# A change to a kernel

A Trainium2 kernel in Tile. Each change is traced through the code before it is run; then its result is given, and at the end why.

## The inputs

From the reference program:

~~~python
kernel_name = 'mk_gnn_resnorm_d1_gnn_r8_220b8f'
_drawn_inputs = setup_inputs
def setup_inputs(seed: int=0):
    np.random.seed(seed)
    _w = jnp.asarray
    def _rec_inputs():
        import jax
        import jax.numpy as jnp
        _gk = jax.random.key(seed)
        x = -0.0005121 + 1.001 * jax.random.normal(jax.random.fold_in(_gk, 1), (6250, 64), jnp.float32)
        _s = jax.random.randint(jax.random.fold_in(_gk, 2), (100000,), 0, 6250, jnp.int32)
        _d = jax.random.randint(jax.random.fold_in(_gk, 3), (100000,), 0, 6250, jnp.int32)
        _loop = jnp.arange(6250, dtype=jnp.int32)
        src = jnp.concatenate([_s, _d, _loop])
        dst = jnp.concatenate([_d, _s, _loop])
        _o = jnp.argsort(dst, stable=True)
        src = src[_o]
        dst = dst[_o]
        edge_attr_64 = -8.16379e-05 + 0.999858 * jax.random.normal(jax.random.fold_in(_gk, 11), (206250, 64), jnp.float32)
        return (x, src, dst, edge_attr_64)
    x, src, dst, edge_attr_64 = _rec_inputs()
    def _L0_gnn_setup():
        import jax, jax.numpy as jnp
        import numpy as np
        N = 6250
        EG = 200000
        IN = 64
        OUT = 64
        H = 4
        D = OUT // H
        key = jax.random.key(seed)
        ks = jax.random.split(key, 12)
        s = 1.0 / np.sqrt(IN)
        return {'x': jax.random.normal(ks[0], (N, IN), jnp.float32), 'edge_attr': jax.random.normal(ks[1], (EG, IN), jnp.float32), 'edge_index': jax.random.randint(ks[2], (2, EG), 0, N, jnp.int32), 'Wq': jax.random.uniform(ks[3], (OUT, IN), jnp.float32, -s, s), 'bq': jax.random.uniform(ks[4], (OUT,), jnp.float32, -s, s), 'Wk': jax.random.uniform(ks[5], (OUT, IN), jnp.float32, -s, s), 'bk': jax.random.uniform(ks[6], (OUT,), jnp.float32, -s, s), 'We': jax.random.uniform(ks[7], (OUT, IN), jnp.float32, -s, s), 'be': jax.random.uniform(ks[8], (OUT,), jnp.float32, -s, s), 'Wv': jax.random.uniform(ks[9], (OUT, IN), jnp.float32, -s, s), 'bv': jax.random.uniform(ks[10], (OUT,), jnp.float32, -s, s)}
    _L0_gnn_all = _L0_gnn_setup()
    _L0_gnn_in = {k: v for k, v in _L0_gnn_all.items() if k in ('Wq', 'bq', 'Wk', 'bk', 'We', 'be', 'Wv', 'bv')}
    del _L0_gnn_all
    return {'x': x, 'src': src, 'dst': dst, 'edge_attr_64': edge_attr_64, 'L0_gnn_Wq': _L0_gnn_in['Wq'], 'L0_gnn_bq': _L0_gnn_in['bq'], 'L0_gnn_Wk': _L0_gnn_in['Wk'], 'L0_gnn_bk': _L0_gnn_in['bk'], 'L0_gnn_We': _L0_gnn_in['We'], 'L0_gnn_be': _L0_gnn_in['be'], 'L0_gnn_Wv': _L0_gnn_in['Wv'], 'L0_gnn_bv': _L0_gnn_in['bv']}
def setup_inputs(seed=0):
    import zlib
    import numpy as np
    out = dict(_drawn_inputs(seed))
    spreads = {}
    factors = {'L0_gnn_bq': 2.919}
    for name, (base, spread) in spreads.items():
        noise = np.random.default_rng([zlib.crc32(name.encode()), seed]).standard_normal(out[name].shape)
        drawn = base * np.exp(spread * noise) if base else spread * noise
        out[name] = jnp.asarray(drawn.astype(out[name].dtype))
    for name, factor in factors.items():
        out[name] = (out[name] * factor).astype(out[name].dtype)
    return out
~~~

## The kernel

This version passes the check below. Parts that the changes do not touch are left out, as marked.

~~~python
from contextlib import ExitStack
import concourse.bass as bass
import concourse.tile as tile
from concourse import mybir
from concourse._compat import with_exitstack
F32 = mybir.dt.float32
BF16 = mybir.dt.bfloat16
I32 = mybir.dt.int32
AF = mybir.ActivationFunctionType
OP = mybir.AluOpType
AX = mybir.AxisListType
P = 128
N = 6250
C = 64
H = 4
D = C // H
E = 206250
T = -(-E // P)
G = 8
NG = -(-T // G)
STEPS = [(g, 2) for g in range(0, NG - 8, 2)] + [(g, 1) for g in range(NG - 8, NG)]
NS = len(STEPS)
NR2 = 112
LG = 2
RG = 16
NB = 50
NR = P * NB
RING = 8
STEP = 31
SLACK = 27
BATCHES = 16, 32, 47
KEYS = 26 * 8
W = 42
CB = 10
KVB = 5
XG = 4
THIRD = 4
TB = 4
PAD = N
SPARE = N + 1
TABLES = 4
BIG = N // P
REST = N - BIG * P
def tiles_of(g):
    return min(G, T - g * G)
def tiles_in(s):
    return sum(tiles_of(g) for g in groups_of(s))
def groups_of(s):
    return range(STEPS[s][0], STEPS[s][0] + STEPS[s][1])
LAST = NS - 8 - 1
PAIRS = [*range(LAST + 1), *range(LAST + 1, NS - 3, 2)]
TARGET = {p: p + (2 if p <= LAST else 3) for p in PAIRS}
def picks_in(p):
    return p in PAIRS
def second_of(s):
    return s if s <= LAST else s - 1 if s - 1 in PAIRS else None
def picks_third(s):
    return picks_in(s) and s % THIRD == 0 and STEPS[TARGET[s]][1] == 2
def is_picked(g, j):
    s = max(s for s in range(NS) if STEPS[s][0] <= g)
    n = tiles_of(g)
    return any(TARGET[p] == s and g == groups_of(s)[-1] and j >= n - 2 - picks_third(p) for p in PAIRS)
ROWED = 6
ROWS = 8
COLUMN = 2 * G - 4
def is_rowed(s):
    return s % ROWED == 0 and 2 * ROWED <= s < NS - 8
def about_where(g):
    return STEP * g + g // 32
def layer_norm(nc, pool, acc, p, b):
    mean = pool.tile([P, b], F32, name="mean")[:p]
    nc.vector.tensor_reduce(mean, acc, axis=AX.X, op=OP.add)
    nc.vector.tensor_scalar(mean, mean, 1.0 / C, None, op0=OP.mult)
    nc.vector.tensor_sub(acc, acc, mean[:, :, None].to_broadcast([p, b, C]))
    sq = pool.tile([P, b, C], F32, name="sq")[:p]
    nc.scalar.activation(sq, acc, AF.Square)
    var = pool.tile([P, b], F32, name="var")[:p]
# ... lines 78 to 83 left out
def tile_gnn(ctx: ExitStack, tc: tile.TileContext, x, xT, wT, bias, beT, weT, eT, src, dst, dst_rows,
             src_rows, out):
    nc = tc.nc
    consts = ctx.enter_context(tc.tile_pool(name="consts", bufs=1))
    dram = ctx.enter_context(tc.tile_pool(name="dram", bufs=1, space=bass.MemoryType.DRAM))
    ctx.enter_context(tc.manual_schedule())
    kv_tab = dram.tile([NR, 2 * C], F32, name="kv_tab")
    q3_tab = dram.tile([NR, 3 * C], BF16, name="q3_tab")
    kv_v = kv_tab.rearrange("(p b) c -> p b c", p=P)
    q3_v = q3_tab.rearrange("(p b) (i c) -> p b i c", p=P, i=3)
    src_i = consts.tile([P, T], I32, name="src_i")
    dst_i = consts.tile([P, T], I32, name="dst_i")
    kvs = [consts.tile([P, 2 * G, 2 * C], F32, name=f"kv{i}") for i in range(KVB)]
    def kv_of(g):
        s = max(s for s in range(NS) if STEPS[s][0] <= g)
        j = (g - STEPS[s][0]) * G
        return kvs[s % KVB][:, j:j + G, :]
    diff = consts.tile([P, P], I32, name="diff")
    nc.gpsimd.iota(diff, pattern=[[1, P]], base=0, channel_multiplier=-1)
    col_i = consts.tile([P, P], I32, name="col_i")
    nc.gpsimd.iota(col_i, pattern=[[1, P]], base=0, channel_multiplier=0)
    row_i = consts.tile([P, 1], I32, name="row_i")
    nc.gpsimd.iota(row_i, pattern=[[0, 1]], base=0, channel_multiplier=1)
    ident = consts.tile([P, P], F32, name="ident")
    ident_b = consts.tile([P, P], BF16, name="ident_b")
    row = consts.tile([P, 1], F32, name="row")
    row3 = consts.tile([P, 1], F32, name="row3")
    row50 = consts.tile([P, P], F32, name="row50")
    block2 = consts.tile([P, NB, 2], BF16, name="block2")
    row_b = consts.tile([P, 1], BF16, name="row_b")
    minus_row3 = consts.tile([P, 1], F32, name="minus_row3")
    one_p = consts.tile([P, 1], F32, name="one_p")
    ones_b = consts.tile([3, P], BF16, name="ones_b")
    key = consts.tile([P, T, 2], BF16, name="key")
    key_i = consts.tile([P, KEYS], I32, name="key_i")
    base = consts.tile([2, NR2], I32, name="base")
    above = consts.tile([P, 7, 32], F32, name="above")
    below = consts.tile([P, 7, 32], F32, name="below")
    key_rows = consts.tile([NR2, 2, G * P], BF16, name="key_rows")
    n_wide = consts.tile([1, 1], I32, name="n_wide")
    we_sb = consts.tile([P, 2 * C], F32, name="we_sb")
    be_p = consts.tile([3, G, C], BF16, name="be_p")
    wkv = consts.tile([P, 2, 2 * C], F32, name="wkv")
    bkv_p = consts.tile([3, G // 2, 2 * C], BF16, name="bkv_p")
    parts = consts.tile([P, NB, 3, C], BF16, name="parts")
    be_all = consts.tile([P, C], F32, name="be_all")
    minus_b = consts.tile([P, P], BF16, name="minus_b")
    acc = consts.tile([P, RING, 4, C], F32, name="acc")
    loads = ctx.enter_context(tc.tile_pool(name="loads", bufs=4))
    windows = ctx.enter_context(tc.tile_pool(name="windows", bufs=8))
    ET, QW, at = {}, {}, {}
    def fetch_edges(q):
        lo, hi = q * LG * G // 2, min((q + 1) * LG * G, T) // 2
        et = loads.tile([P, LG * G // 2, P], F32, name="et")
        nc.sync.dma_start(et[:, :hi - lo, :], eT[:, lo:hi, :])
        for g in range(q * LG, min((q + 1) * LG, NG)):
            ET[g] = et[:, (g % LG) * G // 2:(g % LG + 1) * G // 2, :]
    def fetch_queries(g):
        if g % RG == 0:
            for i in range(2):
                _, vs = nc.values_load_multi_w_load_instructions(
                    base[i:i + 1, g // 2:(g + RG) // 2], engines=[mybir.EngineType.SP], min_val=0,
                    max_val=N, skip_runtime_bounds_check_because="the least of some destinations")
                for k, v in enumerate(vs):
                    at[g + 2 * k + i] = v
        QW[g] = windows.tile([3 * W, C], BF16, name="qw")
        nc.sync.dma_start(QW[g], q3_tab[bass.ds(at[g], W), :].rearrange("n (i c) -> (n i) c", i=3))
    with tc.tile_pool(name="nodes", bufs=1) as nodes, \
            tc.tile_pool(name="chunks", bufs=3) as chunks, \
            tc.tile_pool(name="npsum", bufs=4, space=bass.MemoryType.PSUM) as npsum:
        nc.vector.memset(acc, 0.0)
        about_i = nodes.tile([NG // 2, 2], I32, name="about_i")
        nc.gpsimd.iota(about_i, pattern=[[STEP, 2]], base=0, channel_multiplier=2 * STEP)
        from_i = nodes.tile([P, 7, 32], I32, name="from_i")
        nc.gpsimd.iota(from_i, pattern=[[32 * STEP + 1, 7], [STEP, 32]], base=P - SLACK,
                       channel_multiplier=0)
        block_i = nodes.tile([P, NB, 2], I32, name="block_i")
        nc.gpsimd.iota(block_i, pattern=[[1, NB], [0, 2]], base=0, channel_multiplier=0)
        over_i = nodes.tile([P, 6], I32, name="over_i")
        nc.gpsimd.iota(over_i, pattern=[[-16, 6]], base=-16, channel_multiplier=1)
        three_i = nodes.tile([P, W], I32, name="three_i")
        nc.gpsimd.iota(three_i, pattern=[[-3, W]], base=-3, channel_multiplier=1)
        src_x = nodes.tile([P, XG * G], I32, name="src_x")
        nc.scalar.dma_start(src_x, src[:, :XG * G])
        w_sb = nodes.tile([C + 1, 3 * C], F32, name="w_sb")
        nc.sync.dma_start(w_sb[:C, :], wT)
        nc.sync.dma_start(w_sb[C:C + 1, :], bias)
        xT_sb = nodes.tile([C + 1, NR], F32, name="xT_sb")
        rows_i = nodes.tile([NR2, 2, G * P], I32, name="rows_i")
# ... lines 173 to 181 left out
        bkv = nodes.tile([3, 2 * C], F32, name="bkv")
        nc.sync.dma_start(bkv, bias[:, :2 * C].to_broadcast([3, 2 * C]))
        be_sb = nodes.tile([3, C], F32, name="be_sb")
# ... lines 185 to 189 left out
        XS = [nodes.tile([P, G, C], F32, name=f"xs{g}") for g in range(XG)]
# ... lines 191 to 198 left out
        about = nodes.tile([NG // 2, 2], F32, name="about")
        nc.vector.tensor_copy(about, about_i)
        over = nodes.tile([P, 6], F32, name="over")
        nc.vector.tensor_scalar(over, over_i, -0.5, None, op0=OP.is_gt)
        more32 = nodes.tile([P, 1], F32, name="more32")
        nc.vector.tensor_reduce(more32, over, axis=AX.X, op=OP.add)
        nc.vector.tensor_scalar(about, about, more32[:NG // 2], None, op0=OP.add)
        three = nodes.tile([P, W], F32, name="three")
# ... lines 207 to 216 left out
        def three_parts(out_, values, n, times):
            part = nodes.tile([3, n], BF16, name="part", bufs=2)
            mask = nodes.tile([3, 1], F32, name="mask", bufs=2)
            cut = nodes.tile([3, n], F32, name="cut", bufs=2)
            nc.vector.memset(cut, 0.0)
            for i in range(3):
                nc.vector.tensor_copy(part, values)
                nc.vector.tensor_scalar(mask, row[:3], float(i), None, op0=OP.is_equal)
                nc.vector.scalar_tensor_tensor(cut, part, mask, cut, op0=OP.mult, op1=OP.add)
                if i < 2:
                    nc.vector.tensor_sub(values, values, part)
            nc.vector.tensor_copy(out_, cut[:, None, :].to_broadcast([3, times, n]))
        def weights():
            nc.vector.tensor_scalar(wkv[:, :, :C], wkv[:, :, :C], 1.0 / D ** 0.5, None, op0=OP.mult)
            nc.vector.tensor_scalar(bkv[:, :C], bkv[:, :C], 1.0 / D ** 0.5, None, op0=OP.mult)
            three_parts(bkv_p, bkv, 2 * C, G // 2)
        most = nodes.tile([NR2, 2], F32, name="most")
        least = nodes.tile([NR2, 2], F32, name="least")
        def destinations():
            turned = npsum.tile([2, NR2], F32, name="ps")
# ... lines 237 to 240 left out
            off = nodes.tile([NG // 2, 2], F32, name="off")
# ... lines 242 to 246 left out
            wide = nodes.tile([NR2, 1], F32, name="wide")
            nc.vector.tensor_reduce(wide, most, axis=AX.X, op=OP.add)
            one = nodes.tile([NR2, 1], F32, name="one")
# ... lines 250 to 254 left out
        def masks():
            nc.vector.tensor_scalar(from_i, from_i, P - 1, None, op0=OP.bitwise_and)
            from_f = nodes.tile([P, 7, 32], F32, name="from_f")
            nc.vector.tensor_copy(from_f, from_i)
            nc.vector.tensor_scalar(above, from_f, row, None, op0=OP.is_le)
            nc.vector.tensor_scalar(below, from_f, row, None, op0=OP.is_gt)
        q3 = nodes.tile([P, NB, 3, C], BF16, name="q3")
        for i in range(NB // CB):
            bs = slice(i * CB, (i + 1) * CB)
            kv_sb = chunks.tile([P, CB, 2 * C], F32, name="kv_sb")
            for b in range(0, CB, 2):
                ps = npsum.tile([P, 2, 2 * C], F32, name="ps")
# ... lines 267 to 285 left out
        def rest_of_q():
            q, two = late.pop(0)
            nc.scalar.activation(q3[:, two, 1], q, AF.Copy)
            nc.vector.tensor_sub(q3[:, two, 2], q, q3[:, two, 1])
        for i in range(NB // CB):
            for b in range(0, CB, 2):
                two = slice(i * CB + b, i * CB + b + 2)
                ps = npsum.tile([P, 2, 2 * C], F32, name="ps")
# ... lines 294 to 305 left out
            bs = slice(i * CB, (i + 1) * CB)
            nc.sync.dma_start(q3_v[:, bs], q3[:, bs])
        three_parts(be_p, be_sb, C, G)
        masks()
        pw = npsum.tile([1, 1], F32, name="ps")
# ... lines 311 to 314 left out
        def x_turned(g, h):
            tp = npsum.tile([P, 2, P], F32, name="tp", bufs=2)
            for u in range(2):
                j = 4 * h + 2 * u
                nc.tensor.transpose(tp[:, u, :], XS[g][:, j:j + 2, :].rearrange("p j c -> p (j c)"),
                                    ident)
            xe = nodes.tile([P, 2, P], F32, name="xe", bufs=2)
            nc.scalar.activation(xe, tp, AF.Copy)
            return xe
        def first_kv(g, h, xe):
            pv = npsum.tile([P, 4, 2 * C], F32, name="pv", bufs=2)
            nc.tensor.matmul(pv, ones_b, bkv_p, start=True, stop=False, skip_group_check=True)
            for u in range(2):
                nc.tensor.matmul(pv[:, 2 * u:2 * u + 2, :], xe[:, u, :], wkv, start=False,
                                 stop=u == 1, skip_group_check=True)
            nc.scalar.activation(kv_of(g)[:, 4 * h:4 * h + 4, :], pv, AF.Copy)
        halves = []
        def parts_of_x(b):
            n = min(TB, NB - b)
            px = npsum.tile([P, 2, 2 * C], F32, name="ps").rearrange("p i (j c) -> p (i j) c", j=2)
            px = px[:, :n]
            for u in range(n):
                nc.tensor.transpose(px[:, u, :], xT_sb[:C, (b + u) * P:(b + u + 1) * P],
                                    ident[:C, :C])
            nc.scalar.activation(parts[:, b:b + n, 0], px, AF.Copy)
            nc.vector.tensor_sub(px, px, parts[:, b:b + n, 0])
            halves.append((px, b, n))
        def rest_of_x():
            px, b, n = halves.pop(0)
            nc.scalar.activation(parts[:, b:b + n, 1], px, AF.Copy)
            nc.vector.tensor_sub(parts[:, b:b + n, 2], px, parts[:, b:b + n, 1])
        order = [(g, h) for g in range(XG) for h in range(2)]
        blocks = list(range(0, NB, TB))
        xe = x_turned(*order[0])
        for i, gh in enumerate(order):
            following = x_turned(*order[i + 1]) if i + 1 < len(order) else None
            for b in blocks[2 * i:2 * i + 2]:
                parts_of_x(b)
# ... lines 353 to 356 left out
    def edge_values(pe, et, n, biased=False):
        if not biased:
            nc.tensor.matmul(pe[:, :n, :], ones_b, be_p[:, :n, :], start=True, stop=False,
                             skip_group_check=True)
        for u in range(n // 2):
            nc.tensor.matmul(pe[:, 2 * u:2 * u + 2, :], et[:, u, :], we_sb, start=False,
                             stop=u == n // 2 - 1, skip_group_check=True)
    def keys(t0):
        n = min(KEYS, T - t0)
        nc.vector.tensor_scalar(key_i[:, :n], dst_i[:, t0:t0 + n], P - 1, None, op0=OP.bitwise_and)
        nc.vector.tensor_copy(key[:, t0:t0 + n], key_i[:, :n, None].to_broadcast([P, n, 2]))
    def gather_kv(g, j):
        t = g * G + j
        nc.gpsimd.indirect_dma_start(
            out=kv_of(g)[:, j, :], out_offset=None, in_=kv_tab[:, :],
            in_offset=bass.IndirectOffsetOnAxis(ap=src_i[:, t:t + 1], axis=0))
    for g in range(XG, 2 * KVB - 2):
        for j in range(G):
            if not is_picked(g, j):
                gather_kv(g, j)
    rv = nc.values_load(n_wide[0:1, 0:1], min_val=0, max_val=NR2 * 4)
    with tc.If(rv == 0) as branch:
        with tc.tile_pool(name="work", bufs=2) as work, \
                tc.tile_pool(name="accp", bufs=1) as accp, \
                tc.tile_pool(name="fixed", bufs=1, space=bass.MemoryType.PSUM) as fixed, \
                tc.tile_pool(name="psum", bufs=1, space=bass.MemoryType.PSUM) as psum:
            TO, OH, PE, PQ, M3, PA = ({} for _ in range(6))
            small = fixed.tile([P, 4 * P], F32, name="small")
            col, *from_b = (small[:, i * C:(i + 1) * C].bitcast(BF16) for i in range(4))
            score_all = small[:, 4 * C:4 * C + 2 * G * H]
            pa = small[:, 5 * C:8 * C].rearrange("p (i c) -> p i c", i=3)
            nc.tensor.transpose(col, row_b[:, 0:1].to_broadcast([P, P]), ident_b)
            src_f = accp.tile([P, PAIRS[-1] + 1, 2], F32, name="src_f")
            full = NS - 8 - 2
            for i in range(2):
                t0 = 3 * 2 * G - 2 + i
                nc.vector.tensor_copy(src_f[:, :full, i],
                                      src_i[:, t0:t0 + 2 * G * (full - 1) + 1:2 * G])
            for p in PAIRS[full:]:
                t0 = STEPS[TARGET[p]][0] * G + tiles_in(TARGET[p]) - 2
                nc.vector.tensor_copy(src_f[:, p], src_i[:, t0:t0 + 2])
            thirds = [s for s in range(NS) if picks_third(s)]
            src_f3 = accp.tile([P, len(thirds)], F32, name="src_f3")
            t0 = (thirds[0] + 3) * 2 * G - 3
            nc.vector.tensor_copy(src_f3, src_i[:, t0:t0 + 2 * G * THIRD * (len(thirds) - 1) + 1:
                                                2 * G * THIRD])
            pick = fixed.tile([P, 4 * P], F32, name="pick")
            rows3 = pick[:, :6 * C].rearrange("p (k i c) -> p k i c", k=2, i=3)
            pe_all = fixed.tile([P, 2 * G, C], F32, name="pe")
            HOT, FAR, X, R3 = {}, {}, {}, {}
            def pairs(ap):
                return ap.rearrange("p (a b) -> p a b", b=2)
            def wanted(s, i):
                return picks_third(s) if i == 2 else picks_in(s)
            def sources(s, i):
                if wanted(s, i):
                    FAR[s, i] = work.tile([P, P], BF16, name="far", bufs=3)
                    nc.scalar.activation(FAR[s, i], row50, AF.Identity, scale=-1.0,
                                         bias=src_f3[:, thirds.index(s):][:, :1] if i == 2 else
                                         src_f[:, s, i:i + 1])
            def sources_turned(s, i):
                if wanted(s, i):
                    nc.tensor.transpose(from_b[i], FAR.pop((s, i)), ident_b)
            def blocks(h):
                return slice(h * NB // 2, (h + 1) * NB // 2)
            def hots(s, i, h):
                if wanted(s, i):
                    HOT[s, i, h] = work.tile([P, NB // 2, P], BF16, name="hot", bufs=5)
                    shape = [P, NB // 2, P // 2, 2]
                    nc.vector.tensor_tensor(
                        HOT[s, i, h].rearrange("p b (a c) -> p b a c", c=2),
                        pairs(from_b[i])[:, None].to_broadcast(shape),
                        block2[:, blocks(h), None, :].to_broadcast(shape), op=OP.is_equal)
            def picks(s, i, h):
                if wanted(s, i):
                    hot = HOT.pop((s, i, h))
                    if i == 2 and h == 0:
                        R3[s] = psum.tile([P, G, P], F32, name="pb")
                    to = (rows3[:, i] if i < 2 else
                          R3[s].rearrange("p g e -> p (g e)")[:, :3 * C].rearrange("p (i c) -> p i c", i=3))
                    for k in range(NB // 2):
                        b = h * NB // 2 + k
                        nc.tensor.matmul(to, hot[:, k, :], parts[:, b], start=b == 0,
                                         stop=b == NB - 1)
            def picked_third(s):
                if picks_third(s):
                    to = R3.pop(s).rearrange("p g e -> p (g e)")[:, :3 * C]
                    nc.vector.tensor_reduce(X[s][:, 0], to.rearrange("p (i c) -> p c i", i=3),
                                            axis=AX.X, op=OP.add)
            def picked(s):
                if picks_in(s):
                    X[s] = work.tile([P, 3, C], F32, name="xp")
                    nc.vector.tensor_reduce(X[s][:, 1:], rows3.rearrange("p k i c -> p k c i"),
                                            axis=AX.X, op=OP.add)
            def picked_turned(s):
                if picks_in(s):
                    room = psum.tile([P, G, P], F32, name="pb")
                    xe = work.tile([P, 2, P], F32, name="xe")
                    nc.tensor.transpose(room[:, 0, :], X[s][:, 1:].rearrange("p k c -> p (k c)"), ident)
                    if picks_third(s):
                        nc.tensor.transpose(room[:C, 1, :], X[s][:, 0], ident)
                    nc.scalar.activation(xe[:, 0], room[:, 0, :], AF.Copy)
                    if picks_third(s):
                        nc.scalar.activation(xe[:C, 1], room[:C, 1, :], AF.Copy)
                    X[s] = xe, room[:, 4:7, :]
            def picked_kv(s):
                if picks_in(s):
                    xe, kv = X.pop(s)
                    lo = 0 if picks_third(s) else 1
                    n = tiles_in(TARGET[s])
                    nc.tensor.matmul(kv[:, lo:], ones_b, bkv_p[:, lo:3], start=True, stop=False,
                                     skip_group_check=True)
                    nc.tensor.matmul(kv[:, 1:], xe[:, 0], wkv, start=False, stop=lo == 1,
                                     skip_group_check=True)
                    if lo == 0:
                        nc.tensor.matmul(kv[:, 0], xe[:C, 1], wkv[:C, 0], start=False, stop=True,
                                         skip_group_check=True)
                    nc.scalar.activation(kvs[TARGET[s] % KVB][:, n - 3 + lo:n, :], kv[:, lo:], AF.Copy)
            def gather(s):
                for g in groups_of(s):
                    for j in range(tiles_of(g)):
                        if is_rowed(s) and (g - STEPS[s][0]) * G + j == COLUMN:
                            continue
                        if not is_picked(g, j):
                            gather_kv(g, j)
            RS, RK = {}, {}
            def fetch_rows(s):
                to = -(-(s + 3) // ROWED) * ROWED
                k = s - (to - 2 - ROWED)
                if not is_rowed(to):
                    return
                if k == 0:
                    RS[to] = work.tile([1, P], I32, name="rs")
                    t = STEPS[to][0] * G + COLUMN
                    nc.sync.dma_start(RS[to], src_rows[t:t + 1, :])
                    RK[to] = work.tile([P, 2 * C], F32, name="rk")
                for lo in range(k * P // ROWED // ROWS * ROWS, (k + 1) * P // ROWED // ROWS * ROWS, ROWS):
                    _, vs = nc.values_load_multi_w_load_instructions(
                        RS[to][:, lo:lo + ROWS], engines=[mybir.EngineType.SP], min_val=0, max_val=N,
                        skip_runtime_bounds_check_because="sources are nodes")
                    for i, v in enumerate(vs):
                        nc.sync.dma_start(RK[to][lo + i:lo + i + 1, :], kv_tab[bass.ds(v, 1), :])
            def rows_fetched(s):
                if is_rowed(s):
                    nc.scalar.activation(kvs[s % KVB][:, COLUMN, :], RK.pop(s), AF.Copy)
            def spread(g):
                pb = psum.tile([P, G, P], F32, name="pb")
                for b in range(0, tiles_of(g), 4):
                    nc.tensor.matmul(pb[:, b:b + 4, :],
                                     ident_b[:NR2, g // 2:g // 2 + 1].to_broadcast([NR2, P]),
                                     key_rows[:, g % 2, b * P:(b + 4) * P], start=True, stop=True)
                return pb
            def edges(s, k):
                g = STEPS[s][0] + k
                PE[s] = pe_all
                edge_values(PE[s][:, k * G:(k + 1) * G], ET[g], tiles_of(g), s > 0)
            def biases(s):
                n = tiles_in(s)
                nc.scalar.activation(pe_all[:, :n, :], be_all[:, None, :].to_broadcast([P, n, C]),
                                     AF.Copy)
            def onehot_rows(g, pb):
                n = tiles_of(g)
                TO[g] = work.tile([3 * W, G, P], BF16, name="to", bufs=4)
                nc.scalar.activation(TO[g][:, :n, :], pb[:3 * W, :n, :], AF.Square,
                                     bias=minus_row3[:3 * W])
            def onehot_rows_rest(g):
                n = tiles_of(g)
                nc.scalar.activation(TO[g][:, :n, :], TO[g][:, :n, :], AF.Relu, bias=one_p[:3 * W],
                                     scale=-1.0)
            def onehot_edges(s):
                n, t0 = tiles_in(s), STEPS[s][0] * G
                OH[s] = work.tile([P, 2 * G, P], BF16, name="of")
                shape = [P, n, P // 2, 2]
                nc.vector.tensor_tensor(OH[s].rearrange("p t (a c) -> p t a c", c=2)[:, :n],
                                        pairs(col)[:, None].to_broadcast(shape),
                                        key[:, t0:t0 + n, None, :].to_broadcast(shape),
                                        op=OP.is_equal)
            def queries(s):
                PQ[s] = psum.tile([P, 2 * G, C], F32, name="pq")
                for g in groups_of(s):
                    for j in range(tiles_of(g)):
                        nc.tensor.matmul(PQ[s][:, (g - STEPS[s][0]) * G + j, :], TO[g][:, j, :], QW[g],
                                         start=j == 0, stop=j == tiles_of(g) - 1,
                                         skip_group_check=True)
            def products(s):
                n = tiles_in(s)
                prod = work.tile([P, 2 * G, C], F32, name="prod", bufs=1)
                nc.vector.tensor_mul(prod[:, :n, :], kvs[s % KVB][:, :n, :C], PQ[s][:, :n, :])
                nc.vector.tensor_mul(prod[:, :n, :], prod[:, :n, :], PE[s][:, :n, :])
                return prod
            def scores(s, prod):
                n = tiles_in(s)
                score = score_all[:, :n * H].rearrange("p (g h) -> p g h", h=H)
                nc.vector.tensor_reduce(score, prod[:, :n, :].rearrange("p g (h d) -> p g h d", h=H),
                                        axis=AX.X, op=OP.add)
                nc.vector.tensor_scalar(score, score, -5.0, 5.0, op0=OP.max, op1=OP.min)
                nc.scalar.activation(score, score, AF.Exp)
                return score
            def message(s, score):
                n = tiles_in(s)
                M3[s] = work.tile([P, 2 * G, 3, C], BF16, name="msg3")
                msg = PQ[s]
                nc.vector.tensor_mul(msg[:, :n, :].rearrange("p g (h d) -> p g h d", h=H),
                                     kvs[s % KVB][:, :n, C:].rearrange("p g (h d) -> p g h d", h=H),
                                     score[:, :, :, None].to_broadcast([P, n, H, D]))
                nc.scalar.activation(M3[s][:, :n, 0, :], msg[:, :n, :], AF.Copy)
                return msg
            def minus(s, msg, i):
                n = tiles_in(s)
                for lo in range(0, n, G):
                    hi = min(n, lo + G)
                    nc.tensor.matmul(msg[:, lo:hi, :], minus_b, M3[s][:, lo:hi, i, :], start=False,
                                     stop=True, skip_group_check=True)
                nc.scalar.activation(M3[s][:, :n, i + 1, :], msg[:, :n, :], AF.Copy)
            def sums(s):
                n = tiles_in(s)
                PA[s] = pa
                for j in range(n):
                    nc.tensor.matmul(PA[s], OH[s][:, j, :], M3[s][:, j], start=j == 0, stop=j == n - 1)
            def mask_of(mask, s):
                g = STEPS[s][0]
                return mask[:, g // 32, g % 32:g % 32 + 1]
            def first_row(s):
                return about_where(STEPS[s][0]) - SLACK
            def add(s):
                b = first_row(s) // P
                for k, mask in ((b, above), (b + 1, below)):
                    if 0 <= k < BIG + 1:
                        slot = acc[:, k % RING, :3]
                        nc.vector.scalar_tensor_tensor(slot, PA[s], mask_of(mask, s), slot,
                                                       op0=OP.mult, op1=OP.add)
            B = BIG + 1
            y = accp.tile([P, B, C], F32, name="y")
            stats = accp.tile([P, B, 2], F32, name="stats")
            rstd = accp.tile([P, B], F32, name="rstd")
            due = {b: min([s for s in range(NS) if first_row(s) >= (b + 1) * P] + [NS])
                   for b in range(B)}
            assert due[B - 3] <= NS - 4 and due[B - 2] < NS and first_row(NS - 1) // P == B - 1
            assert BATCHES[-1] == B - 2
            def close(b):
                slot = acc[:, b % RING]
                nc.vector.tensor_reduce(y[:, b, :], slot.rearrange("p i c -> p c i"), axis=AX.X,
                                        op=OP.add)
                if b + RING < B:
                    nc.vector.memset(slot[:, :3], 0.0)
                    n = P if b + RING < BIG else REST
                    nc.sync.dma_start(slot[:n, 3], x[(b + RING) * P:(b + RING) * P + n, :])
            def spreads(b):
                six = work.tile([P, 6], F32, name="six")
                nc.vector.bn_stats(six, y[:, b, :])
                nc.vector.bn_aggr(stats[:, b, :], six)
            def roots(lo, hi):
                nc.vector.tensor_scalar(rstd[:, lo:hi], stats[:, lo:hi, 1], 1e-5, None, op0=OP.add)
                nc.scalar.activation(rstd[:, lo:hi], rstd[:, lo:hi], AF.Sqrt)
            def scales(lo, hi):
                nc.vector.reciprocal(rstd[:, lo:hi], rstd[:, lo:hi])
            def norm(b):
                nc.vector.tensor_scalar(y[:, b, :], y[:, b, :], stats[:, b, 0:1], rstd[:, b:b + 1],
                                        op0=OP.subtract, op1=OP.mult)
                n = P if b < BIG else REST
                nc.sync.dma_start(out[b * P:b * P + n, :], y[:n, b, :])
            def last_add(s):
                t = work.tile([P, C], F32, name="t")
                nc.vector.tensor_reduce(t, PA[s].rearrange("p i c -> p c i"), axis=AX.X, op=OP.add)
                nc.vector.scalar_tensor_tensor(y[:, B - 1, :], t, mask_of(above, s), y[:, B - 1, :],
                                               op0=OP.mult, op1=OP.add)
            closed, scaled, normed = 0, 0, 0
            sources(0, 0)
            sources_turned(0, 0)
            keys(0)
            for k, g in enumerate(groups_of(0)):
                onehot_rows(g, spread(g))
                onehot_rows_rest(g)
                edges(0, k)
            queries(0)
            onehot_edges(0)
            sources(0, 1)
            sources(1, 0)
            sources(0, 2)
            for h in range(2):
                hots(0, 0, h)
            for s in range(NS):
                more = s + 1 < NS
                for g in groups_of(s):
                    if g % LG == 0 and g + 2 * LG < NG:
                        fetch_edges(g // LG + 2)
                if s + 2 < NS:
                    for g in groups_of(s + 2):
                        fetch_queries(g)
                fetch_rows(s)
                nexts = list(groups_of(s + 1)) if more else []
                if s:
                    sums(s - 1)
                sources_turned(second_of(s), 1)
                sources_turned(s + 1, 0)
                sources_turned(s, 2)
                prod = products(s)
                picked(second_of(s - 1))
                picked_third(s - 1)
                if more:
                    onehot_rows(nexts[0], spread(nexts[0]))
                picks(s, 0, 0)
                score = scores(s, prod)
                if more:
                    biases(s + 1)
                    onehot_rows_rest(nexts[0])
                if s:
                    add(s - 1)
                msg = message(s, score)
                if s + KVB - 1 < NS:
                    gather(s + KVB - 1)
                if nexts[1:]:
                    onehot_rows(nexts[1], spread(nexts[1]))
                for k in range(len(nexts)):
                    edges(s + 1, k)
                minus(s, msg, 0)
                picked_turned(second_of(s - 1))
                if nexts[1:]:
                    onehot_rows_rest(nexts[1])
                hots(second_of(s), 1, 0)
                picks(s, 0, 1)
                minus(s, msg, 1)
                picked_kv(second_of(s - 1))
                if not more:
                    close(B - 2)
                    spreads(B - 2)
                hots(second_of(s), 1, 1)
                picks(second_of(s), 1, 0)
                sources(second_of(s + 1), 1)
                sources(s + 2, 0)
                sources(s + 1, 2)
                if more:
                    rows_fetched(s + 1)
                    if nexts[0] * G % KEYS == 0:
                        keys(nexts[0] * G)
                    onehot_edges(s + 1)
                    queries(s + 1)
                picks(second_of(s), 1, 1)
                for h in range(2):
                    hots(s, 2, h)
                for h in range(2):
                    picks(s, 2, h)
                for h in range(2):
                    hots(s + 1, 0, h)
                if more:
                    while closed < B - 2 and due[closed] <= s:
                        close(closed)
                        spreads(closed)
                        closed += 1
                    if closed in BATCHES and closed > scaled:
                        roots(scaled, closed)
                        scales(scaled, closed)
# ... lines 709 to 713 left out
            assert normed == B - 2
            sums(NS - 1)
            roots(B - 2, B - 1)
            close(B - 1)
            last_add(NS - 1)
            spreads(B - 1)
            roots(B - 1, B)
# ... lines 721 to 724 left out
    with branch.Else():
        sums = [dram.tile([NR, C], F32, name=f"sums{i}") for i in range(TABLES)]
        with tc.tile_pool(name="gconsts", bufs=1) as gc, \
                tc.tile_pool(name="gloads", bufs=3) as loads, \
                tc.tile_pool(name="ggath", bufs=3) as gath, \
                tc.tile_pool(name="gwork", bufs=2) as work, \
                tc.tile_pool(name="gpsum", bufs=2, space=bass.MemoryType.PSUM) as psum:
            zeros = gc.tile([P, NB * C], F32, name="zeros")
# ... lines 733 to 735 left out
            q_tab = dram.tile([NR, C], F32, name="q_tab")
            q_sb = gc.tile([P, NB, C], F32, name="q_sb")
            parts = gc.tile([P, NB, 3, C], BF16, name="parts")
            nc.sync.dma_start(parts, q3_v)
            nc.vector.tensor_add(q_sb, parts[:, :, 1], parts[:, :, 2])
            nc.vector.tensor_add(q_sb, q_sb, parts[:, :, 0])
            nc.sync.dma_start(q_tab.rearrange("(p b) c -> p b c", p=P), q_sb)
            upto = gc.tile([P, P], F32, name="upto")
            nc.vector.tensor_scalar(upto, diff, 0.0, None, op0=OP.is_le)
            spare = gc.tile([P, 1], F32, name="spare")
            nc.vector.tensor_scalar(spare, row, float(SPARE), None, op0=OP.add)
            dst_f = gc.tile([P, T], F32, name="dst_f")
            nc.vector.tensor_copy(dst_f, dst_i)
            dst_s = gc.tile([P, T], F32, name="dst_s")
            nc.vector.tensor_scalar(dst_s, dst_f, spare, None, op0=OP.subtract)
            ET, Q, AGG, IDX = {}, {}, {}, {}
            def load(g):
                n = tiles_of(g) // 2
                ET[g] = loads.tile([P, G // 2, P], F32, name="get")
                nc.sync.dma_start(ET[g][:, :n, :], eT[:, g * G // 2:g * G // 2 + n, :])
            def gather(g, j):
                if j == 0:
                    Q[g] = gath.tile([P, G, C], F32, name="gq")
                t = g * G + j
                if g >= 2 * KVB - 2 or is_picked(g, j):
                    gather_kv(g, j)
                nc.gpsimd.indirect_dma_start(
                    out=Q[g][:, j, :], out_offset=None, in_=q_tab[:, :],
                    in_offset=bass.IndirectOffsetOnAxis(ap=dst_i[:, t:t + 1], axis=0))
            def scatter(g, j):
                nc.gpsimd.indirect_dma_start(
                    out=sums[(g * G + j) % TABLES][:, :],
                    out_offset=bass.IndirectOffsetOnAxis(ap=IDX[g][:, j:j + 1], axis=0),
                    in_=AGG[g][:, j, :], in_offset=None, compute_op=OP.add)
            def compute(g):
                n = tiles_of(g)
                t0 = g * G
                same = work.tile([P, G, P], F32, name="same")
                count = work.tile([P, G], F32, name="count")
                for b in range(n // 4):
                    pb = psum.tile([P, 4, P], F32, name="gpb")
# ... lines 777 to 784 left out
                rows = work.tile([P, G], F32, name="rows")
                nc.vector.scalar_tensor_tensor(rows[:, :n], count[:, :n], 1.0, dst_s[:, t0:t0 + n],
                                               op0=OP.is_equal, op1=OP.mult)
                IDX[g] = work.tile([P, G], I32, name="idx", bufs=3)
                nc.vector.tensor_scalar(IDX[g][:, :n], rows[:, :n], spare, None, op0=OP.add)
                pe = psum.tile([P, G, C], F32, name="gpe")
                edge_values(pe, ET[g], n)
                prod = work.tile([P, G, C], F32, name="gprod")
                nc.vector.tensor_mul(prod[:, :n, :], kv_of(g)[:, :n, :C], Q[g][:, :n, :])
                nc.vector.tensor_mul(prod[:, :n, :], prod[:, :n, :], pe[:, :n, :])
                score = work.tile([P, G, H], F32, name="gscore")
# ... lines 796 to 801 left out
                AGG[g] = work.tile([P, G, C], F32, name="agg", bufs=2)
                msg = work.tile([P, G, C], F32, name="gmsg")
# ... lines 804 to 806 left out
                pa = psum.tile([P, G, C], F32, name="gpa")
# ... lines 808 to 824 left out
        with tc.tile_pool(name="last", bufs=1) as last:
            B = BIG + 1
            def both(move, side, ap):
                move(side[:, :BIG, :], ap[:P * BIG, :].rearrange("(p n) c -> p n c", p=P))
                move(side[:REST, BIG, :], ap[P * BIG:N, :])
            acc = last.tile([P, B, C], F32, name="gacc")
            nc.vector.memset(acc[:, BIG, :], 0.0)
            both(nc.sync.dma_start, acc, x)
            for i, s in enumerate(sums):
                part = last.tile([P, B, C], F32, name="part", bufs=2)
# ... lines 835 to 840 left out
def kernel(x, src, dst, edge_attr_64, L0_gnn_Wq, L0_gnn_bq, L0_gnn_Wk, L0_gnn_bk,
# ... lines 842 to 845 left out
    def padded(a, n, value=0):
        a = np.asarray(a)
        return np.concatenate([a, np.full((n - a.shape[0], *a.shape[1:]), value, a.dtype)])
    def whole(a):
        return np.ascontiguousarray(np.asarray(a))
# ... lines 851 to 866 left out
    args = [nc.dram_tensor(n, a.shape, mybir.dt.from_np(a.dtype), kind="ExternalInput").ap()
            for n, a in arrays.items()]
    args.append(nc.dram_tensor("out", (N, C), F32, kind="ExternalOutput").ap())
# ... lines 870 to 873 left out
~~~

## The check

Each version is built for the chip and then run in the instruction-level simulator with its race detector on. The run must end, and the outputs must be finite and agree with the reference within bounds. A version can fail by a data race, a semaphore race, a deadlock, NaN or inf, wrong values, a read of memory that it has not written, or a refusal by the build. The simulator fills memory that was never written with NaN and refuses most reads of bytes that still belong to an earlier tile. Tile gives a tile its slot at its first write; tiles of one tag take their slots in the order in which the code first writes them, while other ready work may be reordered; a deadlock over slots is found when the kernel is built.

## Change 1, to the kernel above

~~~diff
--- before.py
+++ after.py
@@ -34,7 +34,7 @@
 CB = 10
 KVB = 5
 XG = 4
-THIRD = 4
+THIRD = 5
 TB = 4
 PAD = N
 SPARE = N + 1
@@ -48,21 +48,20 @@
 def groups_of(s):
     return range(STEPS[s][0], STEPS[s][0] + STEPS[s][1])
 LAST = NS - 8 - 1
-PAIRS = [*range(LAST + 1), *range(LAST + 1, NS - 3, 2)]
-TARGET = {p: p + (2 if p <= LAST else 3) for p in PAIRS}
-def picks_in(p):
-    return p in PAIRS
-def second_of(s):
-    return s if s <= LAST else s - 1 if s - 1 in PAIRS else None
+def is_rowed2(s):
+    return s % ROWED2 == OFF and ROWED2 < s < NS - 8
+def picks_in(s):
+    return 0 <= s <= LAST
 def picks_third(s):
-    return picks_in(s) and s % THIRD == 0 and STEPS[TARGET[s]][1] == 2
+    return picks_in(s) and s % THIRD == 0 and STEPS[s + 2][1] == 2
 def is_picked(g, j):
     s = max(s for s in range(NS) if STEPS[s][0] <= g)
-    n = tiles_of(g)
-    return any(TARGET[p] == s and g == groups_of(s)[-1] and j >= n - 2 - picks_third(p) for p in PAIRS)
+    return picks_in(s - 2) and g == groups_of(s)[-1] and j >= G - 2 - picks_third(s - 2)
 ROWED = 6
 ROWS = 8
 COLUMN = 2 * G - 4
+ROWED2, OFF = 16, 4
+COLUMN2 = 2 * G - 5
 def is_rowed(s):
     return s % ROWED == 0 and 2 * ROWED <= s < NS - 8
 def about_where(g):
@@ -386,15 +385,15 @@
             score_all = small[:, 4 * C:4 * C + 2 * G * H]
             pa = small[:, 5 * C:8 * C].rearrange("p (i c) -> p i c", i=3)
             nc.tensor.transpose(col, row_b[:, 0:1].to_broadcast([P, P]), ident_b)
-            src_f = accp.tile([P, PAIRS[-1] + 1, 2], F32, name="src_f")
+            src_f = accp.tile([P, LAST + 1, 2], F32, name="src_f")
             full = NS - 8 - 2
             for i in range(2):
                 t0 = 3 * 2 * G - 2 + i
                 nc.vector.tensor_copy(src_f[:, :full, i],
                                       src_i[:, t0:t0 + 2 * G * (full - 1) + 1:2 * G])
-            for p in PAIRS[full:]:
-                t0 = STEPS[TARGET[p]][0] * G + tiles_in(TARGET[p]) - 2
-                nc.vector.tensor_copy(src_f[:, p], src_i[:, t0:t0 + 2])
+            for s in range(full, LAST + 1):
+                t0 = STEPS[s + 2][0] * G + G - 2
+                nc.vector.tensor_copy(src_f[:, s], src_i[:, t0:t0 + 2])
             thirds = [s for s in range(NS) if picks_third(s)]
             src_f3 = accp.tile([P, len(thirds)], F32, name="src_f3")
             t0 = (thirds[0] + 3) * 2 * G - 3
@@ -463,7 +462,7 @@
                 if picks_in(s):
                     xe, kv = X.pop(s)
                     lo = 0 if picks_third(s) else 1
-                    n = tiles_in(TARGET[s])
+                    n = tiles_in(s + 2)
                     nc.tensor.matmul(kv[:, lo:], ones_b, bkv_p[:, lo:3], start=True, stop=False,
                                      skip_group_check=True)
                     nc.tensor.matmul(kv[:, 1:], xe[:, 0], wkv, start=False, stop=lo == 1,
@@ -471,11 +470,12 @@
                     if lo == 0:
                         nc.tensor.matmul(kv[:, 0], xe[:C, 1], wkv[:C, 0], start=False, stop=True,
                                          skip_group_check=True)
-                    nc.scalar.activation(kvs[TARGET[s] % KVB][:, n - 3 + lo:n, :], kv[:, lo:], AF.Copy)
+                    nc.scalar.activation(kvs[(s + 2) % KVB][:, n - 3 + lo:n, :], kv[:, lo:], AF.Copy)
             def gather(s):
                 for g in groups_of(s):
                     for j in range(tiles_of(g)):
-                        if is_rowed(s) and (g - STEPS[s][0]) * G + j == COLUMN:
+                        column = (g - STEPS[s][0]) * G + j
+                        if is_rowed(s) and column == COLUMN or is_rowed2(s) and column == COLUMN2:
                             continue
                         if not is_picked(g, j):
                             gather_kv(g, j)
@@ -496,9 +496,27 @@
                         skip_runtime_bounds_check_because="sources are nodes")
                     for i, v in enumerate(vs):
                         nc.sync.dma_start(RK[to][lo + i:lo + i + 1, :], kv_tab[bass.ds(v, 1), :])
+            def fetch_rows2(s):
+                to = (s + 2 - OFF) // ROWED2 * ROWED2 + ROWED2 + OFF
+                k = s - (to - 2 - ROWED2)
+                if not is_rowed2(to):
+                    return
+                if k == 0:
+                    RS[to, 2] = work.tile([1, P], I32, name="rs2", bufs=1)
+                    t = STEPS[to][0] * G + COLUMN2
+                    nc.sync.dma_start(RS[to, 2], src_rows[t:t + 1, :])
+                    RK[to, 2] = work.tile([P, 2 * C], F32, name="rk2", bufs=1)
+                lo = k * ROWS
+                _, vs = nc.values_load_multi_w_load_instructions(
+                    RS[to, 2][:, lo:lo + ROWS], engines=[mybir.EngineType.Activation], min_val=0,
+                    max_val=N, skip_runtime_bounds_check_because="sources are nodes")
+                for i, v in enumerate(vs):
+                    nc.scalar.dma_start(RK[to, 2][lo + i:lo + i + 1, :], kv_tab[bass.ds(v, 1), :])
             def rows_fetched(s):
                 if is_rowed(s):
                     nc.scalar.activation(kvs[s % KVB][:, COLUMN, :], RK.pop(s), AF.Copy)
+                if is_rowed2(s):
+                    nc.scalar.activation(kvs[s % KVB][:, COLUMN2, :], RK.pop((s, 2)), AF.Copy)
             def spread(g):
                 pb = psum.tile([P, G, P], F32, name="pb")
                 for b in range(0, tiles_of(g), 4):
@@ -647,11 +665,11 @@
                 nexts = list(groups_of(s + 1)) if more else []
                 if s:
                     sums(s - 1)
-                sources_turned(second_of(s), 1)
+                sources_turned(s, 1)
                 sources_turned(s + 1, 0)
                 sources_turned(s, 2)
                 prod = products(s)
-                picked(second_of(s - 1))
+                picked(s - 1)
                 picked_third(s - 1)
                 if more:
                     onehot_rows(nexts[0], spread(nexts[0]))
@@ -670,28 +688,30 @@
                 for k in range(len(nexts)):
                     edges(s + 1, k)
                 minus(s, msg, 0)
-                picked_turned(second_of(s - 1))
                 if nexts[1:]:
                     onehot_rows_rest(nexts[1])
-                hots(second_of(s), 1, 0)
+                hots(s, 1, 0)
                 picks(s, 0, 1)
+                picked_turned(s - 1)
                 minus(s, msg, 1)
-                picked_kv(second_of(s - 1))
                 if not more:
                     close(B - 2)
                     spreads(B - 2)
-                hots(second_of(s), 1, 1)
-                picks(second_of(s), 1, 0)
-                sources(second_of(s + 1), 1)
+                hots(s, 1, 1)
+                picks(s, 1, 0)
+                picked_kv(s - 1)
+                sources(s + 1, 1)
                 sources(s + 2, 0)
                 sources(s + 1, 2)
                 if more:
                     rows_fetched(s + 1)
+                fetch_rows2(s)
+                if more:
                     if nexts[0] * G % KEYS == 0:
                         keys(nexts[0] * G)
                     onehot_edges(s + 1)
                     queries(s + 1)
-                picks(second_of(s), 1, 1)
+                picks(s, 1, 1)
                 for h in range(2):
                     hots(s, 2, h)
                 for h in range(2):
~~~

### Trace

1. The diff, hunk by hunk.
 - Constants: `THIRD` goes from 4 to 5.
 - Helpers: `PAIRS`, `TARGET` and `second_of` go. `is_rowed2`, `ROWED2, OFF = 16, 4` and `COLUMN2 = 2 * G - 5` arrive. `picks_in`, `picks_third` and `is_picked` use target s+2 only.
 - `src_f` becomes `[P, LAST + 1, 2]`, with a new tail copy.
 - `picked_kv` writes `kvs[(s + 2) % KVB]`.
 - `gather` also skips column 11 of rowed2 steps.
 - `fetch_rows2` adds tags `rs2` and `rk2` (pool `work`, `bufs=1`), register loads on Activation, and DMAs on the scalar queue. `rows_fetched` copies `rk2` into `kvs`.
 - The main loop drops `second_of`, moves `picked_turned` and `picked_kv` later (PSUM tag `pb`), and calls `fetch_rows2(s)` after `rows_fetched(s + 1)`.

2. Sizes. T = ceil(206250/128) = 1612, NG = 202, and group 201 has 4 tiles. `STEPS` has 97 double steps (0..96) and 8 single ones, so NS = 105 and LAST = 96. `picks_third` reads `STEPS[s + 2]` only after `picks_in(s)`, so its index is at most 98. `is_rowed2` names `ROWED2` before that constant's line, but it is only called later. Neither raises an error.

3. Does every column still have exactly one source? Picks 0..96 target 2..98. For target 2 (s=0, a third), columns 13, 14 and 15 are picked. For target 97 (group 194), j = 6 and 7 are picked. `picked_kv(95)` has n = 8, lo = 1 and writes columns 6:8, which agrees. Steps 99..104 are now not picked, and `gather` covers them fully. Rowed2 steps are 20, 36, 52, 68 and 84; column 11 is j = 3 of the second group, below the picked 5 or 6. Column 12 stays with `is_rowed`, and steps 36 and 84 use both columns under distinct keys `36` and `(36, 2)`. The coverage holds.

4. Source indices. `full` = 95: s = 0 reads tiles 46 and 47, and s = 94 reads tiles 46+16·94 = 1550 and 1551, the end of step 96. The tail s = 95 reads `STEPS[97][0]*8 + 6` = 1558, and s = 96 reads 1566. Both lie inside 1612. Thirds are 0,5,...,90, 19 entries. `src_f3` starts at tile 45 with stride 80 = 16·5, the last being 1485; for s = 90, target 92 starts at tile 1472 and 1472+13 = 1485. All of `src_f` is written for 0..96, which is all that `wanted` admits.

5. Does moving `picked_turned` and `picked_kv` break the one-slot `pb` tag? In a middle trip the `pb` tiles come as `spread(nexts[0])`, `spread(nexts[1])`, room, then R3[s] if s is a third. Room's last read is the activation in `picked_kv(s - 1)`, after `picks(s, 1, 0)`. The next first write of `pb` is `picks(s, 2, 0)`, later in the same trip, or the next trip's `spread`. Between the two calls stand `minus`, `hots` and `picks` with i = 1, which go to `rows3`. R3[s] is read by `picked_third(s)` in trip s+1 before that trip's `spread`. Every release precedes the next need.

6. Accumulation bits. `rows3` takes 1536 bytes of one bank. `picks(s, 0, 1)` ends group i = 0 before `picks(s, 1, 0)` starts i = 1, so no start flag falls inside an open group. Room's transposes lie in its first bank and `room[:, 4:7, :]` in its second. PSUM space is small 1, pick 1, pe 2, pb 2, pq 2: eight banks, unchanged.

7. Are the picked columns in time? `picked_kv(s - 1)` at trip s writes the buffer of step s+1, while `products(s + 1)` reads it at trip s+1. `gather(s + 4)` fills slot (s-1)%5 after step s-1 is finished. Trip 97 handles pick 96 for step 98. This closes.

8. `far` and `hot`. Trip s turns (s,1), (s+1,0), (s,2) in the order in which they were allocated, then allocates three more: within `bufs=3`. For `hot`, two tiles are live at trip start and at most three in the middle, against five slots. This also closes.

9. `fetch_rows2`, by hand. `to = (s + 2 - OFF) // ROWED2 * ROWED2 + ROWED2 + OFF` = (s-2)//16·16 + 20, and `k` = s - (to-18). s = 0: to = 4, not rowed2, return. s = 2: to = 20, k = 0, and `rs2` and `rk2` are allocated. s = 17: to = 20, k = 15, rows 120..127. s = 18: to = 36, k = 0. So all 128 rows are written, eight per trip. `rs2` for 20 is last read at trip 17, before trip 18 rewrites it. The index loads wait for the `rs2` DMA through Tile's dependency. An HBM row to an SBUF row from the scalar queue is a legal plain HWDGE copy.

10. When is `rk2` for step 20 last read? The loop says `rows_fetched(s + 1)`, and that function does `nc.scalar.activation(kvs[s % KVB][:, COLUMN2, :], RK.pop((s, 2)), AF.Copy)`. For step 20 this is trip 19. The tile for 36 is `RK[to, 2] = work.tile([P, 2 * C], F32, name="rk2", bufs=1)`, allocated at trip 18 and first written at trip 18 by `nc.scalar.dma_start(RK[to, 2][lo + i:lo + i + 1, :], ...)`. Does `rows_fetched` standing ahead of `fetch_rows2` in a trip save it? At trip 18 it is called with 19, and 19 % 16 = 3, so nothing is copied or released. The first write of the second tile therefore stands one whole trip ahead of the last read of the first tile, with one slot between them.

11. Following that wait: the DMA for row 0 of tile 36 needs the slot. The slot is freed by the step-20 activation, which is later in code order and on the same Activation stream. Each engine has one instruction stream, and its DMA's wait is held on the issuing sequencer, as the Trainium skill's DMA page says of semaphore waits. The activation behind it cannot be reached, so the cycle is closed if code order is kept.

12. Could the activation be hoisted? Its data is complete after trip 17, and `kvs[0]` was last used by step 15, so a free scheduler could place it earlier. The kernel enters `tc.manual_schedule()` over this whole region, whose name and hand-interleaved code indicate that the written order is kept. The Trainium skill does not say what that mode does. The older `fetch_rows` starts tile 18 at trip 10 and reads tile 12 at trip 11, the same kind of overlap, but its `rk` has the pool's `bufs=2`. With one slot, the overlap has no room.

13. Remaining places. The else branch gathers a column when `g >= 8` or it is picked, and the groups before 8 contain no rowed2 step, so coverage stays. The SBUF growth is about 1 KiB and the total cannot be formed from the printed lines. Lines 709 to 713 are left out and nothing is assumed of them.

14. Weighing. Picks, indices, PSUM and coverage all close. The `rk2` single slot is needed at trip 18 and freed only at trip 19, on one queue. In the written order this is a slot cycle that the build should find before any simulation. The only escape is a scheduler that hoists the step-20 copy. The forecast is a deadlock.

Verdict before the run: it deadlocks (chance of passing: 9 in 100).

### Result

The version deadlocked.

~~~text
DeadlockException: Deadlock detected!
Tile pb_7619 (needed by I-7620, InstMatmult from kernel.py::523) is waiting for a slot of tag 'pb' (without tag= or offset=, a tile's tag is its name) of pool 'psum' (bufs=1); all of that tag's slots are held by pb_7537.
Tile rk2_7384 (needed by I-7402, InstDMACopy from kernel.py::514) is waiting for a slot of tag 'rk2' (without tag= or offset=, a tile's tag is its name) of pool 'work' (bufs=1); all of that tag's slots are held by rk2_1783.
If the tiles on a line above must be live at the same time, raise bufs= for their tag or give some of them another tag.
  line 890, in kernel: with tile.TileContext(nc) as tc:
~~~

## Trying a fix

Steps 10 and 11 found it: `rk2_7384` waits for `rk2_1783`; `pb_7619`, held by `pb_7537`, likely stands behind the same blocked Activation stream. One repair is to release `rk2` before trip 18's first write; copying one trip earlier does so without adding an SBUF slot.

~~~diff
--- before.py
+++ after.py
@@ -516,6 +516,6 @@
                 if is_rowed(s):
                     nc.scalar.activation(kvs[s % KVB][:, COLUMN, :], RK.pop(s), AF.Copy)
-                if is_rowed2(s):
-                    nc.scalar.activation(kvs[s % KVB][:, COLUMN2, :], RK.pop((s, 2)), AF.Copy)
+                if is_rowed2(s + 1):
+                    nc.scalar.activation(kvs[(s + 1) % KVB][:, COLUMN2, :], RK.pop((s + 1, 2)), AF.Copy)
             def spread(g):
                 pb = psum.tile([P, G, P], F32, name="pb")
~~~

Trip 18 calls `rows_fetched(19)`, which now copies step 20 after trip 17 filled its last rows and before `fetch_rows2(18)` writes the next tile. The target `kvs[0]` was last used by step 15. Steps 36 to 84 follow the same pattern, and no memory is added. The remaining risk is a fault hidden by the deadlock, such as in the Activation register loads or the moved `pb` users; success is likelier. Chance of passing: 82 in 100.

The patched version passed the check.

The pass confirms that releasing `rk2` in trip 18, ahead of tile 36's first write, cures the deadlock within one slot; the patched version was not run on a chip. No waiting `pb` tile remains, which fits the try's reading of that line as a consequence. The patch keeps all of the change and gives up one trip between the last row fetch and the copy. `rs2` needs no mending.

## Why change 1 failed

A tile gets its slot at its first write, so the last read of the tile that holds the only slot must not depend on anything that stands behind the next tile's first write. Here that read stands behind the write on the Activation stream itself. The slot at the first write comes from the description of the check. Before the change there was no `rk2`; the older `rk` overlaps in the same way, but the pool's `bufs=2` gives it room.

On a chip. The build stops while the instructions are being ordered, so no program exists and nothing reaches a chip.

The trace in hindsight. The forecast was right, and by the right cause: steps 10 and 11 decided it. Step 12 rested partly on a guess, reading `tc.manual_schedule()` from its name; the result settles that no hoisting saved the version. Step 5 found the `pb` order sound on its own, and the pass with that order unchanged bears it out. The patched version keeps the moved `picked_turned` and `picked_kv`, the new picks and the indices, so those closures hold in the simulator.

To carry over. When, under `tc.manual_schedule()`, a prefetch spread over many loop trips gets a tag with `bufs=1`, compute the trip of the next tile's first write and the trip of the old tile's last read; if the write comes first and the read stands behind it on the same engine's stream in the written order, or waits for something that does, one slot deadlocks.
